# A change to a kernel

A Trainium2 kernel in raw Bass. Each change is traced through the code before it is run; then its result is given, and at the end why.

## The inputs

The reference program's inputs, by name, type and shape:

~~~text
L0_attn_hidden_states: float32 [8, 512, 128]
L0_attn_Wq: float32 [128, 128]
L0_attn_bq: float32 [128]
L0_attn_Wk: float32 [128, 128]
L0_attn_bk: float32 [128]
L0_attn_Wv: float32 [128, 128]
L0_attn_bv: float32 [128]
L0_attn_Wo: float32 [128, 128]
L0_attn_bo: float32 [128]
L0_attn_lambda_q1: float32 [16]
L0_attn_lambda_k1: float32 [16]
L0_attn_lambda_q2: float32 [16]
L0_attn_lambda_k2: float32 [16]
L0_attn_ln_w: float32 [128]
L0_attn_ln_b: float32 [128]
L0_ffn_W1: float32 [8, 128, 512]
L0_ffn_b1: float32 [8, 512]
L0_ffn_W2: float32 [8, 512, 128]
L0_ffn_b2: float32 [8, 128]
~~~

## The kernel

This version passes the check below. Parts that the changes do not touch are left out, as marked.

~~~python
import concourse.bass as bass
from concourse import mybir
from contextlib import ExitStack
F32 = mybir.dt.float32
BF16 = mybir.dt.bfloat16
I32 = mybir.dt.int32
ALU = mybir.AluOpType
ACT = mybir.ActivationFunctionType
AX = mybir.AxisListType
P = 128
B, S, D = 8, 512, 128
HEADS, HD = 8, 16
HALF = HEADS // 2
C = S // P
NT = B * C
EXP = 8
FF = 4 * D
FC = FF // P
FT = NT + (EXP * (P - 1)) // P
LAM_INIT = 0.8
OUT_SCALE = 1.0 - LAM_INIT
EPS = 1e-5
SCALE = 1.0 / HD ** 0.5
PARTS = 3
Q_PART = [0, 1, 2, 0, 1, 0]
K_PART = [0, 0, 0, 1, 1, 2]
MAX_ROW = len(Q_PART) * HD
KROWS = MAX_ROW + PARTS
VW = 32
XB = 3
STK = 3
PR = 8
T_B2, T_W1, T_B1 = 0, D, D + FF
TW = D + FF + FC
WB = 2
def schedule():
    steps = []
    def at(time, *step):
        steps.append((time, len(steps), step))
    for b in range(B):
        at(-30 + 0.5 * b if b < XB else -21 + b, "load_x", b)
        at(-22 if b == 0 else -21 + b, "norm", b)
        qkv = -21.5 if b == 0 else 32 * b - 20
        at(qkv, "transpose_x", b)
        at(qkv + 1 if b else -21.4, "project", b, 0)
        at(qkv + 3 if b else -21.3, "project", b, 1)
        at(32 * b + 12.6 if b >= 2 else qkv + 5 if b else -21.2, "values", b)
        at(qkv + 6 if b else -21.1, "stack", b)
        for n in range(32 * b, 32 * b + 32):
            at(n, "score", n)
            at(n + 40, "exp", n)
            if n % 4 == 3:
                at(n + 43.5, "pv", n // 4)
        at(32 * b + 32.3, "row_max", b)
        for grp in (2 * b, 2 * b + 1):
            at(16 * grp + 60, "copy_o", grp)
            at(16 * grp + 62.2, "turn_o", grp)
        at(32 * b + 80.1, "norm_o", b)
        at(32 * b + 84.3, "turn_z", b)
        at(32 * b + 86.3, "project_o", b)
        at(max(32 * b + 88, 286 + b), "finish", b)
    at(-12, "route")
    at(-11, "scatter")
    f0, pace = 30.0, 5.6
    for f in range(FT):
        t = f0 + pace * f
        at(t - 6, "load_tile", f)
        at(t - 1.1, "turn_tile", f)
        at(t, "hidden", f, 0)
        at(t + 2.2, "hidden", f, 1)
        at(t + 4.6, "down", f)
        at(t + 5.5, "store_tile", f)
    end = f0 + pace * FT
    at(end + 1.5, "gather")
    at(end + 35, "gate")
    return [s for _, _, s in sorted(steps)]
def gated_attention_moe(nc, x, wq, bq, wk, bk, wv, bv, wo, bo, lq1, lk1, lq2, lk2,
                        ln_w, ln_b, w1, b1, w2, b2, out):
    steps = schedule()
    uses = {}
    for s in steps:
        if s[0] in ("transpose_x", "project", "values", "row_max", "turn_o", "turn_z", "project_o",
                    "route", "turn_tile", "down"):
            uses[s] = len(uses) + 1
    x_v = x.rearrange("b (c p) d -> b p c d", p=P)
    out_v = out.rearrange("b (c p) d -> b p c d", p=P)
    sorted_x = nc.dram_tensor("sorted_x", (FT * P, D), F32, kind="Internal").ap()
    sorted_y = nc.dram_tensor("sorted_y", (FT * P, D), F32, kind="Internal").ap()
    ctx = ExitStack()
    with ctx:
        def sb(name, shape, dt=F32):
            return ctx.enter_context(nc.sbuf_tensor(name, shape, dt))
        def bank(name):
            return ctx.enter_context(nc.psum_tensor(name, [P, 512], F32))
        def sem(name):
            return ctx.enter_context(nc.semaphore(name))
        ident = sb("ident", [P, P])
        before = sb("before", [P, P])
# ... lines 99 to 107 left out
        qk_bias = sb("qk_bias", [P, 2])
# ... lines 109 to 122 left out
        table = sb("table", [P, (EXP + 1) * TW])
        w2_sb = sb("w2_sb", [P, (EXP + 1) * FF])
# ... lines 125 to 128 left out
        mv = sb("mv", [P, 2, C, 2])
        var_eps = sb("var_eps", [P, C])
        rstd = sb("rstd", [P, 2, C])
        shift = sb("shift", [P, 2, C])
        xT = sb("xT", [P, 2, S])
        parts = sb("parts", [P, 2, PARTS, S], BF16)
        rest = sb("rest", [P, S])
        qs = sb("qs", [P, STK, HEADS, S], BF16)
        ks = sb("ks", [P, STK, HEADS, S], BF16)
        va = sb("va", [P, 2, C, HALF, VW])
        neg_max = sb("neg_max", [P, 2, HEADS * C])
        max_parts = sb("max_parts", [HEADS * C, PARTS, P], BF16)
        max_rest = sb("max_rest", [HEADS * C, P])
        probs = sb("probs", [P, PR, S])
        oT = sb("oT", [P, 2, S])
        inv_sum = sb("inv_sum", [P, C * HALF])
        attn = sb("attn", [P, 2, C, D])
        stats_o = sb("stats_o", [P, C, 6])
        mv_o = sb("mv_o", [P, C, 2])
# ... lines 148 to 153 left out
        b2_sb = s_sb[:, 0:EXP + 1, :]
# ... lines 155 to 184 left out
        shared = bank("shared")
        consts_ready = sem("consts_ready")
        iota_ready = sem("iota_ready")
        ident_zero = sem("ident_zero")
        dve_consts = sem("dve_consts")
        small_loaded = sem("small_loaded")
        expert_loaded = sem("expert_loaded")
        lam_dots = sem("lam_dots")
        lam_exps = sem("lam_exps")
        folded = sem("folded")
        lnb_ready = sem("lnb_ready")
        table_ready = sem("table_ready")
        x_loaded = [sem(f"x_loaded{b}") for b in range(B)]
        x_reloaded = [sem(f"x_reloaded{b}") for b in range(B)]
# ... lines 199 to 201 left out
        shared_filled = sem("shared_filled")
# ... lines 203 to 206 left out
        mid_ready = sem("mid_ready")
        low_ready = sem("low_ready")
        stacked = [sem(f"stacked{i}") for i in range(STK)]
        parts_sent = sem("parts_sent")
        va_ready = sem("va_ready")
        score_filled = sem("score_filled")
        max_taken = sem("max_taken")
        max_split = sem("max_split")
        max_stacked = sem("max_stacked")
        exp_filled = sem("exp_filled")
        exp_done = sem("exp_done")
        pv_done = sem("pv_done")
        o_copied = sem("o_copied")
        attn_ready = sem("attn_ready")
        stats_o_ready = sem("stats_o_ready")
        z_ready = sem("z_ready")
# ... lines 223 to 244 left out
        def row(ap):
            return ap.rearrange("(a n) -> a n", a=1)
        SMALL = 10
        @block.sync
        def _(sp):
            def load_x(b):
                if b >= XB:
                    sp.wait_ge(xn_ready, b - XB + 1)
                sp.dma_start(xin[:, b % XB, :, :], x_v[b]).then_inc(x_loaded[b], 16)
# ... lines 254 to 257 left out
            sp.dma_start(wo_sb[:, :], wo).then_inc(small_loaded, 16)
            sp.dma_start(bv_sb[:, :], row(bv).to_broadcast([P, D])).then_inc(small_loaded, 16)
            sp.dma_start(bo_sb[:, :], row(bo).to_broadcast([P, D])).then_inc(small_loaded, 16)
            for i, v in enumerate((bq, bk)):
                if True:
                    sp.dma_start(qk_bias[:, i:i + 1], v.rearrange("(h d) -> d h", d=HD),
                                 allow_slow_non_contiguous=True).then_inc(small_loaded, 16)
            sp.dma_start(lnw_sb[:, :], ln_w.rearrange("(p a) -> p a", a=1)).then_inc(small_loaded, 16)
            sp.dma_start(lnb_sb[:, :], ln_b.rearrange("(p a) -> p a", a=1)).then_inc(small_loaded, 16)
            load_x(1)
            load_x(2)
            for s in steps:
                kind = s[0]
                if kind == "load_x" and s[1] >= XB:
                    load_x(s[1])
                elif kind == "stack":
                    b = s[1]
                    sp.wait_ge(low_ready, 2 * b + 2)
                    if b >= STK:
                        sp.wait_ge(exp_done, 32 * (b - STK + 1))
                    for i, (dst, order) in enumerate(((qs, Q_PART), (ks, K_PART))):
                        for blk, part in enumerate(order):
                            sp.dma_start(dst[blk * HD:(blk + 1) * HD, b % STK, :, :],
                                         parts[:, i, part, :]).then_inc(stacked[b % STK], 16)
                elif kind == "row_max":
                    b = s[1]
                    sp.wait_ge(max_split, b + 1)
                    for part in range(PARTS):
                        sp.dma_start(qs[MAX_ROW + part:MAX_ROW + part + 1, b % STK, :, :],
                                     max_parts[:, part, :]).then_inc(max_stacked, 16)
                elif kind == "load_tile":
                    f = s[1]
                    if f == 0:
                        sp.wait_ge(scattered, 16 * NT)
                        sp.wait_ge(texp_ready, 1)
                        sp.wait_ge(table_ready, 1)
# ... lines 294 to 298 left out
                    e = sp.value_load(texp[0:1, f:f + 1], min_val=0, max_val=EXP - 1)
                    sp.dma_start(pair[:, f % WB, :], table[:, bass.ds(e * TW, 2 * TW)]).then_inc(pair_loaded[f % WB], 16)
                elif kind == "store_tile":
                    f = s[1]
# ... lines 303 to 315 left out
        def _(pool):
            chain = [0]
            def link(ins):
                chain[0] += 1
                ins.then_inc(pool_chain, 1)
                pool.wait_ge(pool_chain, chain[0])
            g = nc.gpsimd
            link(g.memset(ident[:, :], 0.0))
            link(g.affine_select(out=ident[:, :], in_=ident[:, :], compare_op=ALU.not_equal, fill=1.0,
                                 base=0, pattern=[[-1, P]], channel_multiplier=1))
            link(g.memset(ones[:, :], 1.0))
            link(g.affine_select(out=before[:, :], in_=ones[:, :], compare_op=ALU.is_gt, fill=0.0,
                                 base=0, pattern=[[1, P]], channel_multiplier=-1))
            g.memset(neg_half[:, :], -0.5).then_inc(consts_ready, 1)
            link(g.iota(iota_i[:, :], pattern=[[1, 40]], base=0, channel_multiplier=0))
            g.tensor_copy(iota[:, :], iota_i[:, :]).then_inc(iota_ready, 1)
            tab = table[:, :].rearrange("p (e w) -> p e w", e=EXP + 1)
            w2v = w2_sb[:, :].rearrange("p (e w) -> p e w", e=EXP + 1)
            def load_experts():
                for e0, n, src in ((0, EXP, 0), (EXP, 1, 0)):
                    pool.dma_start(tab[:, e0:e0 + n, T_W1:T_W1 + FF],
                                   w1[src:src + n].rearrange("e p n -> p e n")).then_inc(expert_loaded, 16)
                    pool.dma_start(b2_sb[:, e0:e0 + n, :].rearrange("p e d -> p (e d)"),
                                   row(b2[src:src + n].rearrange("e d -> (e d)")).to_broadcast([P, n * D])).then_inc(expert_loaded, 16)
                    for e in range(n):
                        pool.dma_start(tab[:, e0 + e, T_B1:T_B1 + FC],
                                       b1[src + e].rearrange("(c p) -> p c", p=P),
                                       allow_slow_non_contiguous=True).then_inc(expert_loaded, 16)
                        pool.dma_start(w2v[:, e0 + e, :].rearrange("p (c n) -> p c n", c=FC),
                                       w2[src + e].rearrange("(c p) n -> p c n", p=P)).then_inc(expert_loaded, 16)
            for s in steps:
                kind = s[0]
                if kind == "norm":
                    b = s[1]
                    if b == 0:
                        pool.wait_ge(consts_ready, 1)
                    pool.wait_ge(stats_ready, b + 1)
                    if b >= 2:
                        pool.wait_ge(xn_ready, b - 1)
                    link(g.tensor_scalar(var_eps[:, :], mv[:, b % 2, :, 1], EPS, None, ALU.add))
                    link(g.tensor_tensor(rstd[:, b % 2, :], var_eps[:, :], neg_half[:, :], ALU.pow))
# ... lines 357 to 359 left out
                elif kind == "project":
                    b, i = s[1:]
                    n = 2 * b + i
                    pool.wait_ge(rest_ready, n + 1)
                    if b >= 1:
                        pool.wait_ge(stacked[(b - 1) % STK], 12 * 16 * ((b - 1) // STK + 1))
                    g.tensor_copy(parts[:, i, 1, :], rest[:, :]).then_inc(mid_ready, 1)
                    pool.wait_ge(mid_ready, n + 1)
                    g.tensor_tensor(parts[:, i, 2, :], rest[:, :], parts[:, i, 1, :],
                                    ALU.subtract).then_inc(low_ready, 1)
                    if n == 1:
                        load_experts()
                elif kind == "norm_o":
                    b = s[1]
                    pool.wait_ge(stats_o_ready, b + 1)
                    if b >= 1:
                        pool.wait_ge(shared_filled, uses[("turn_z", b - 1)] + 1)
                    link(g.tensor_scalar(var_eps_o[:, :], mv_o[:, :, 1], EPS, None, ALU.add))
                    link(g.tensor_tensor(rstd_o[:, :], var_eps_o[:, :], neg_half[:, :], ALU.pow))
# ... lines 379 to 384 left out
                elif kind == "route":
                    g.memset(xs[:, :, :], 0.0).then_inc(ident_zero, 1)
                    pool.wait_ge(ident_zero, 1)
                    pool.dma_start(sorted_x.rearrange("(f p) d -> p f d", p=P),
                                   xs[:, 0:1, :].to_broadcast([P, FT, D])).then_inc(sorted_zeroed, 16)
                elif kind == "scatter":
                    pool.wait_ge(sorted_zeroed, 16)
                    pool.wait_ge(slots_ready, 1)
                    pool.wait_ge(xn_ready, B)
                    for t in range(NT):
                        pool.indirect_dma_start(
                            sorted_x, bass.IndirectOffsetOnAxis(ap=slot[:, t:t + 1], axis=0),
                            xn[:, t, :], None).then_inc(scattered, 16)
                elif kind == "gather":
                    for i in range(2):
                        pool.wait_ge(y_stored[i], 16 * len(range(i, FT, 2)))
                    pool.wait_ge(scattered, 16 * NT)
                    for t in range(NT):
                        pool.indirect_dma_start(
# ... lines 404 to 406 left out
        def _(act):
            a = nc.scalar
            act.dma_start(lams[:, 0, :], row(lq1).to_broadcast([P, HD])).then_inc(lam_dots, 16)
            act.dma_start(lams[:, 1, :], row(lq2).to_broadcast([P, HD])).then_inc(lam_dots, 16)
            act.dma_start(lams[:, 2, :], row(lk1).to_broadcast([P, HD])).then_inc(lam_dots, 16)
            act.dma_start(lams[:, 3, :], row(lk2).to_broadcast([P, HD])).then_inc(lam_dots, 16)
            act.wait_ge(lam_dots, 65)
            a.activation(lam_exp[:, :], lam_dot[:, :], ACT.Exp).then_inc(lam_exps, 1)
            for s in steps:
                kind = s[0]
                if kind == "norm":
                    b = s[1]
                    act.wait_ge(rstd_ready, b + 1)
                    for c in range(C):
                        last = a.activation(xn[:, C * b + c, :], xin[:, b % XB, c, :], ACT.Identity,
                                            bias=shift[:, b % 2, c:c + 1], scale=rstd[:, b % 2, c:c + 1])
                    last.then_inc(xn_ready, 1)
                elif kind == "project":
                    b, i = s[1:]
                    act.wait_ge(shared_filled, uses[s] + 1)
                    if b >= 1:
                        act.wait_ge(stacked[(b - 1) % STK], 12 * 16 * ((b - 1) // STK + 1))
                    a.activation(parts[:, i, 0, :], shared[:, :], ACT.Identity,
                                 bias=qk_bias[:, i:i + 1]).then_inc(high_ready, 1)
                elif kind == "exp":
                    n = s[1]
                    act.wait_ge(exp_filled, n + 1)
                    if n >= PR:
                        act.wait_ge(pv_done, (n - PR) // 4 + 1)
# ... lines 436 to 448 left out
                elif kind == "hidden" and s[2] == 0:
                    f = s[1]
                    act.wait_ge(hid_filled[0], f + 1)
                    if f >= 2:
                        act.wait_ge(shared_filled, uses[("down", f - 2)] + 1)
                    for c in range(FC):
                        last = a.activation(hT[:, f % 2, c, :], hid_bank[0][:, c * P:(c + 1) * P], ACT.Relu,
                                            bias=pair[:, f % WB, T_B1 + c:T_B1 + c + 1])
                    last.then_inc(hid_ready[0], 1)
                elif kind == "gate":
                    for half in range(2):
                        for b in range(B // 2 * half, B // 2 * (half + 1)):
                            act.wait_ge(gathered[b], 16 * C)
                        part = yg[:, NT // 2 * half:NT // 2 * (half + 1), :]
                        a.activation(part, part, ACT.Silu, scale=0.5).then_inc(gate_ready, 1)
        @block.vector
        def _(dve):
            v = nc.vector
            chain = [0]
            def link(ins):
                chain[0] += 1
                ins.then_inc(dve_chain, 1)
                dve.wait_ge(dve_chain, chain[0])
            for i in range(STK):
                v.memset(ks[MAX_ROW:KROWS, i, :, :], 1.0)
            v.memset(zeros, 0.0)
            link(v.memset(va[:, :, :, :, HD:VW], 0.0))
            v.memset(va[:, :, :, :, HD:HD + 1], 1.0).then_inc(dve_consts, 1)
            def fold():
                dve.wait_ge(lam_dots, 64)
                link(v.tensor_tensor(lam_prod[:, :, :], lams[:, 0:2, :], lams[:, 2:4, :], ALU.mult))
# ... lines 480 to 488 left out
                v.scalar_tensor_tensor(wv_eff[:, :], wv_sb[:, w:2 * w], neg_lam[:, 0:1], wv_sb[:, 0:w],
                                       ALU.mult, ALU.add)
                v.scalar_tensor_tensor(bv_eff[:, :], bv_sb[:, w:2 * w], neg_lam[:, 0:1], bv_sb[:, 0:w],
                                       ALU.mult, ALU.add)
                link(v.tensor_scalar(wo_eff[:, :], wo_sb[:, :], lnw_sb[:, 0:1], OUT_SCALE, ALU.mult, ALU.mult))
                dve.wait_ge(consts_ready, 1)
                v.tensor_scalar(lnb_wide[:, :], ones[:, :], lnb_sb[:, 0:1], OUT_SCALE,
                                ALU.mult, ALU.mult).then_inc(folded, 1)
                dve.wait_ge(shared_filled, 1)
                link(v.tensor_tensor(bo_eff[:, :], shared[:, 0:D], bo_sb[:, :], ALU.add))
                v.memset(v01[:, 0:1], 0.0).then_inc(shared_free, 1)
            def build_table():
                dve.wait_ge(expert_loaded, 16 * (4 + 2 * (EXP + 1)))
                tab = table[:, :].rearrange("p (e w) -> p e w", e=EXP + 1)
                b2v = b2_sb
                v.tensor_copy(tab[:, EXP, T_B2:T_B2 + D], b2v[:, EXP, :])
                v.tensor_tensor(tab[:, 0:EXP, T_B2:T_B2 + D], b2v[:, 0:EXP, :], b2v[:, 1:EXP + 1, :],
                                ALU.add).then_inc(table_ready, 1)
            def route(use):
                dve.wait_ge(xn_ready, B)
                dve.wait_ge(iota_ready, 1)
# ... lines 510 to 551 left out
            for s in steps:
# ... lines 553 to 568 left out
                elif kind == "transpose_x":
                    b = s[1]
                    dve.wait_ge(shared_filled, uses[s] + 1)
                    if b >= 2:
                        dve.wait_ge(shared_filled, uses[("values", b - 2)] + 1)
                    v.tensor_copy(xT[:, b % 2, :], shared[:, :]).then_inc(xT_ready, 1)
                elif kind == "project":
                    b, i = s[1:]
                    dve.wait_ge(high_ready, 2 * b + i + 1)
                    if b + i >= 1:
                        dve.wait_ge(low_ready, 2 * b + i)
                    v.scalar_tensor_tensor(rest[:, :], shared[:, :], qk_bias[:, i:i + 1], parts[:, i, 0, :],
                                           ALU.add, ALU.subtract).then_inc(rest_ready, 1)
                elif kind == "values":
                    b = s[1]
                    dve.wait_ge(shared_filled, uses[s] + 1)
                    if b >= 2:
                        dve.wait_ge(pv_done, 8 * (b - 1))
                    w = HALF * HD
                    v.tensor_tensor(va[:, b % 2, :, :, 0:HD],
                                    shared[:, 0:C * w].rearrange("p (c i d) -> p c i d", c=C, d=HD),
                                    bv_eff[:, :].rearrange("p (i d) -> p i d", d=HD).unsqueeze(1)
                                    .to_broadcast([P, C, HALF, HD]), ALU.add).then_inc(va_ready, 1)
                elif kind == "score":
                    n = s[1]
                    b, col = divmod(n, HEADS * C)
                    dve.wait_ge(score_filled, n + 1)
                    if col == 0 and b >= 2:
                        dve.wait_ge(max_split, b - 1)
                    v.tensor_reduce(neg_max[:, b % 2, col:col + 1], score_bank[n % 2][:, :], AX.X, ALU.max,
                                    negate=True).then_inc(max_taken, 1)
                elif kind == "row_max":
                    b = s[1]
                    dve.wait_ge(shared_filled, uses[s] + 1)
                    if b >= 1:
                        dve.wait_ge(max_stacked, 16 * PARTS * b)
                    rows = shared[0:HEADS * C, 0:P]
                    link(v.tensor_copy(max_parts[:, 0, :], rows))
                    link(v.tensor_tensor(max_rest[:, :], rows, max_parts[:, 0, :], ALU.subtract))
                    link(v.tensor_copy(max_parts[:, 1, :], max_rest[:, :]))
                    v.tensor_tensor(max_parts[:, 2, :], max_rest[:, :], max_parts[:, 1, :],
                                    ALU.subtract).then_inc(max_split, 1)
                elif kind == "turn_o":
                    grp = s[1]
                    b, g2 = divmod(grp, 2)
                    dve.wait_ge(shared_filled, uses[s] + 1)
                    if grp >= 4:
                        dve.wait_ge(z_ready, b - 1)
                    o4 = shared[:, :].rearrange("p (c i w) -> p c i w", c=C, w=VW)
                    link(v.reciprocal(inv_sum[:, :], shared[:, :].rearrange("p (n w) -> p n w", w=VW)[:, :, HD]))
                    v.tensor_tensor(attn[:, b % 2, :, g2 * HALF * HD:(g2 + 1) * HALF * HD]
                                    .rearrange("p c (i d) -> p c i d", d=HD), o4[:, :, :, 0:HD],
                                    inv_sum[:, :].rearrange("p (c i) -> p c i", c=C).unsqueeze(3)
                                    .to_broadcast([P, C, HALF, HD]), ALU.mult).then_inc(attn_ready, 1)
                elif kind == "norm_o":
                    b = s[1]
# ... lines 625 to 641 left out
                elif kind == "turn_tile":
# ... lines 643 to 664 left out
                elif kind == "finish":
                    b = s[1]
                    dve.wait_ge(gate_ready, 1 if b < B // 2 else 2)
                    dve.wait_ge(x_reloaded[b], 16)
                    dve.wait_ge(s_ready, b + 1)
# ... lines 670 to 674 left out
        def _(pe):
            t = nc.tensor
            def free(use):
                pe.wait_ge(shared_free_of(use - 1)[0], shared_free_of(use - 1)[1])
            reader = {0: (shared_free, 1)}
            for s, use in uses.items():
                kind = s[0]
                reader[use] = {
                    "transpose_x": lambda: (xT_ready, s[1] + 1),
                    "project": lambda: (rest_ready, 2 * s[1] + s[2] + 1),
                    "values": lambda: (va_ready, s[1] + 1),
                    "row_max": lambda: (max_split, s[1] + 1),
                    "turn_o": lambda: (attn_ready, s[1] + 1),
                    "turn_z": lambda: (zT_ready, s[1] + 1),
                    "project_o": lambda: (s_ready, s[1] + 1),
                    "route": lambda: (shared_free, 2),
                    "turn_tile": lambda: (xsT_ready, s[1] + 1),
                    "down": lambda: (y_ready, s[1] + 1),
                }[kind]()
            def shared_free_of(use):
                return reader[use]
            pe.wait_ge(folded, 1)
            pe.wait_ge(consts_ready, 1)
            t.matmul(shared[:, 0:D], lnb_wide[:, :], wo_sb[:, :], start=True, stop=True).then_inc(shared_filled, 1)
            expert = [None] * FT
            for s in steps:
                kind = s[0]
                if kind == "transpose_x":
                    b = s[1]
                    pe.wait_ge(xn_ready, b + 1)
                    free(uses[s])
                    for c in range(C):
                        last = t.transpose(shared[:, c * P:(c + 1) * P], xn[:, C * b + c, :], ident[:, :])
                    last.then_inc(shared_filled, 1)
                elif kind == "project":
# ... lines 710 to 712 left out
                    free(uses[s])
                    t.matmul(shared[:, :], wqk[:, i, :], xT[:, b % 2, :], start=True, stop=True).then_inc(shared_filled, 1)
                elif kind == "values":
                    b = s[1]
                    free(uses[s])
                    w = HALF * HD
                    for c in range(C):
                        last = t.matmul(shared[:, c * w:(c + 1) * w], xT[:, b % 2, c * P:(c + 1) * P], wv_eff[:, :],
                                        start=True, stop=True)
                    last.then_inc(shared_filled, 1)
                elif kind == "score":
                    n = s[1]
                    b, col = divmod(n, HEADS * C)
                    hh, c = divmod(col, C)
                    if col == 0:
                        pe.wait_ge(stacked[b % STK], 12 * 16 * (b // STK + 1))
                    if n >= 2:
                        pe.wait_ge(max_taken, n - 1)
                    t.matmul(score_bank[n % 2][:, :], qs[0:MAX_ROW, b % STK, hh, c * P:(c + 1) * P],
                             ks[0:MAX_ROW, b % STK, hh, :], start=True, stop=True).then_inc(score_filled, 1)
                elif kind == "row_max":
                    b = s[1]
                    pe.wait_ge(max_taken, HEADS * C * (b + 1))
                    free(uses[s])
                    t.transpose(shared[0:HEADS * C, 0:P], neg_max[:, b % 2, :], ident[:, :]).then_inc(shared_filled, 1)
                elif kind == "exp":
                    n = s[1]
                    b, r = divmod(n, HEADS * C)
                    g2, r = divmod(r, C * HALF)
                    kc, i = divmod(r, HALF)
                    hh = g2 * HALF + i
                    if n % (HEADS * C) == 0:
                        pe.wait_ge(max_stacked, 16 * PARTS * (b + 1))
                        if b == 0:
                            pe.wait_ge(dve_consts, 1)
                    if n >= 2:
                        pe.wait_ge(exp_done, n - 1)
                    t.matmul(exp_bank[n % 2][:, :], ks[0:KROWS, b % STK, hh, kc * P:(kc + 1) * P],
                             qs[0:KROWS, b % STK, hh, :], start=True, stop=True).then_inc(exp_filled, 1)
                elif kind == "pv":
                    n4 = s[1]
                    grp, kc = divmod(n4, C)
                    b = grp // 2
                    pe.wait_ge(exp_done, 4 * n4 + 4)
                    if n4 % (2 * C) == 0:
                        pe.wait_ge(va_ready, b + 1)
                    if kc == 0 and grp >= 1:
                        pe.wait_ge(o_copied, grp)
                    for i in range(HALF):
                        last = t.matmul(pv_bank[VW * i:VW * (i + 1), :], va[:, b % 2, kc, i, :],
                                        probs[:, (4 * n4 + i) % PR, :], start=(kc == 0), stop=(kc == C - 1))
                    last.then_inc(pv_done, 1)
                elif kind == "turn_o":
                    grp = s[1]
                    pe.wait_ge(o_copied, grp + 1)
                    free(uses[s])
                    for c in range(C):
# ... lines 770 to 789 left out
                elif kind == "turn_tile":
# ... lines 791 to 817 left out
_INS = ["L0_attn_hidden_states", "L0_attn_Wq", "L0_attn_bq", "L0_attn_Wk", "L0_attn_bk", "L0_attn_Wv", "L0_attn_bv",
        "L0_attn_Wo", "L0_attn_bo", "L0_attn_lambda_q1", "L0_attn_lambda_k1", "L0_attn_lambda_q2",
        "L0_attn_lambda_k2", "L0_attn_ln_w", "L0_attn_ln_b", "L0_ffn_W1", "L0_ffn_b1", "L0_ffn_W2", "L0_ffn_b2"]
_OUTS = [((8, 512, 128), "float32")]
def kernel(**inputs):
# ... lines 823 to 828 left out
    for name in _INS:
        a = _np.ascontiguousarray(inputs[name])
        arrays[f"in_{name}_dram"] = a
        args.append(nc.dram_tensor(f"in_{name}_dram", a.shape, _mybir.dt.from_np(a.dtype), kind="ExternalInput").ap())
    for i, (shape, dtype) in enumerate(_OUTS):
        dt = _mybir.dt.from_np(_np.dtype(dtype))
        args.append(nc.dram_tensor(f"out_{i}_dram", shape, dt, kind="ExternalOutput").ap())
# ... lines 836 to 839 left out
~~~

## The check

Each version is built for the chip and then run in the instruction-level simulator with its race detector on. The run must end, and the outputs must be finite and agree with the reference within bounds. A version can fail by a data race, a semaphore race, a deadlock, NaN or inf, wrong values, a read of memory that it has not written, or a refusal by the build. The simulator fills memory that was never written with NaN and refuses most reads of bytes that still belong to an earlier tile.

## Change 1, to the kernel above

~~~diff
--- before.py
+++ after.py
@@ -32,6 +32,8 @@
 PR = 8
 T_B2, T_W1, T_B1 = 0, D, D + FF
 TW = D + FF + FC
+LAG = 24
+FFN_FIRST, FFN_PACE = 60.0, 4.6
 WB = 2
 def schedule():
     steps = []
@@ -40,47 +42,51 @@
     for b in range(B):
         at(-30 + 0.5 * b if b < XB else -21 + b, "load_x", b)
         at(-22 if b == 0 else -21 + b, "norm", b)
-        qkv = -21.5 if b == 0 else 32 * b - 20
+        qkv = -21.5 if b == 0 else 32 * b - 24
         at(qkv, "transpose_x", b)
-        at(qkv + 1 if b else -21.4, "project", b, 0)
-        at(qkv + 3 if b else -21.3, "project", b, 1)
-        at(32 * b + 12.6 if b >= 2 else qkv + 5 if b else -21.2, "values", b)
-        at(qkv + 6 if b else -21.1, "stack", b)
+        at(qkv + 3 if b else -21.4, "project", b, 0)
+        at(qkv + 7 if b else -21.3, "project", b, 1)
+        at(32 * b + LAG - 27.8 if b else -21.2, "values", b)
+        at(qkv + 12.5 if b else -21.1, "stack", b)
         for n in range(32 * b, 32 * b + 32):
             at(n, "score", n)
-            at(n + 40, "exp", n)
+            at(n + LAG, "exp", n)
             if n % 4 == 3:
-                at(n + 43.5, "pv", n // 4)
-        at(32 * b + 32.3, "row_max", b)
+                at(n + LAG + 3.5, "pv", n // 4)
         for grp in (2 * b, 2 * b + 1):
-            at(16 * grp + 60, "copy_o", grp)
-            at(16 * grp + 62.2, "turn_o", grp)
-        at(32 * b + 80.1, "norm_o", b)
-        at(32 * b + 84.3, "turn_z", b)
-        at(32 * b + 86.3, "project_o", b)
-        at(max(32 * b + 88, 286 + b), "finish", b)
+            at(16 * grp + 15.5, "split_max", grp)
+            at(16 * grp + 17.6, "turn_max", grp)
+            at(16 * grp + LAG + 20, "copy_o", grp)
+            at(16 * grp + LAG + 22.2, "turn_o", grp)
+        at(32 * b + LAG + 39.5, "norm_o", b)
+        at(32 * b + LAG + 46.3, "turn_z", b)
+        at(32 * b + LAG + 49.3, "project_o", b)
+    at(-12.5, "b1")
     at(-12, "route")
     at(-11, "scatter")
-    f0, pace = 30.0, 5.6
+    f0, pace = FFN_FIRST, FFN_PACE
     for f in range(FT):
         t = f0 + pace * f
-        at(t - 6, "load_tile", f)
-        at(t - 1.1, "turn_tile", f)
+        at(t - 1.5 * pace, "load_tile", f)
+        at(t - 0.25 * pace, "turn_tile", f)
         at(t, "hidden", f, 0)
-        at(t + 2.2, "hidden", f, 1)
-        at(t + 4.6, "down", f)
-        at(t + 5.5, "store_tile", f)
-    end = f0 + pace * FT
-    at(end + 1.5, "gather")
-    at(end + 35, "gate")
+        at(t + 0.45 * pace, "hidden", f, 1)
+        at(t + 1.15 * pace, "down", f)
+        at(t + 1.3 * pace, "store_tile", f)
+    end = f0 + pace * (FT + 0.5)
+    at(end, "gather")
+    gate = end + 38
+    at(gate, "gate")
+    for b in range(B):
+        at(max(32 * b + LAG + 55, gate + 1 + b), "finish", b)
     return [s for _, _, s in sorted(steps)]
 def gated_attention_moe(nc, x, wq, bq, wk, bk, wv, bv, wo, bo, lq1, lk1, lq2, lk2,
                         ln_w, ln_b, w1, b1, w2, b2, out):
     steps = schedule()
     uses = {}
     for s in steps:
-        if s[0] in ("transpose_x", "project", "values", "row_max", "turn_o", "turn_z", "project_o",
-                    "route", "turn_tile", "down"):
+        if s[0] in ("transpose_x", "project", "values", "turn_max", "turn_o", "turn_z", "project_o",
+                    "route", "b1", "turn_tile", "down"):
             uses[s] = len(uses) + 1
     x_v = x.rearrange("b (c p) d -> b p c d", p=P)
     out_v = out.rearrange("b (c p) d -> b p c d", p=P)
@@ -132,13 +138,17 @@
         shift = sb("shift", [P, 2, C])
         xT = sb("xT", [P, 2, S])
         parts = sb("parts", [P, 2, PARTS, S], BF16)
-        rest = sb("rest", [P, S])
+        rest = sb("rest", [P, 2, S])
         qs = sb("qs", [P, STK, HEADS, S], BF16)
         ks = sb("ks", [P, STK, HEADS, S], BF16)
         va = sb("va", [P, 2, C, HALF, VW])
         neg_max = sb("neg_max", [P, 2, HEADS * C])
-        max_parts = sb("max_parts", [HEADS * C, PARTS, P], BF16)
-        max_rest = sb("max_rest", [HEADS * C, P])
+        max_parts = sb("max_parts", [P, 2, PARTS, 16], BF16)
+        max_rest = sb("max_rest", [P, 2, 16])
+        max_rows = sb("max_rows", [PARTS * 16, 2, P], BF16)
+        ident_bf = sb("ident_bf", [P, P], BF16)
+        ones_bf = sb("ones_bf", [PARTS, S], BF16)
+        b1_rows = sb("b1_rows", [EXP * FC, P])
         probs = sb("probs", [P, PR, S])
         oT = sb("oT", [P, 2, S])
         inv_sum = sb("inv_sum", [P, C * HALF])
@@ -189,6 +199,7 @@
         dve_consts = sem("dve_consts")
         small_loaded = sem("small_loaded")
         expert_loaded = sem("expert_loaded")
+        b1_loaded = sem("b1_loaded")
         lam_dots = sem("lam_dots")
         lam_exps = sem("lam_exps")
         folded = sem("folded")
@@ -212,7 +223,10 @@
         score_filled = sem("score_filled")
         max_taken = sem("max_taken")
         max_split = sem("max_split")
+        max_turned = sem("max_turned")
         max_stacked = sem("max_stacked")
+        b1_ready = sem("b1_ready")
+        ones_stacked = sem("ones_stacked")
         exp_filled = sem("exp_filled")
         exp_done = sem("exp_done")
         pv_done = sem("pv_done")
@@ -266,6 +280,10 @@
             sp.dma_start(lnb_sb[:, :], ln_b.rearrange("(p a) -> p a", a=1)).then_inc(small_loaded, 16)
             load_x(1)
             load_x(2)
+            sp.wait_ge(dve_consts, 1)
+            for i in range(STK):
+                sp.dma_start(ks[MAX_ROW:KROWS, i, :, :],
+                             ones_bf[:, :].unsqueeze(1).to_broadcast([PARTS, HEADS, S])).then_inc(ones_stacked, 16)
             for s in steps:
                 kind = s[0]
                 if kind == "load_x" and s[1] >= XB:
@@ -279,12 +297,12 @@
                         for blk, part in enumerate(order):
                             sp.dma_start(dst[blk * HD:(blk + 1) * HD, b % STK, :, :],
                                          parts[:, i, part, :]).then_inc(stacked[b % STK], 16)
-                elif kind == "row_max":
-                    b = s[1]
-                    sp.wait_ge(max_split, b + 1)
-                    for part in range(PARTS):
-                        sp.dma_start(qs[MAX_ROW + part:MAX_ROW + part + 1, b % STK, :, :],
-                                     max_parts[:, part, :]).then_inc(max_stacked, 16)
+                elif kind == "turn_max":
+                    grp = s[1]
+                    b, g2 = divmod(grp, 2)
+                    sp.wait_ge(max_turned, grp + 1)
+                    sp.dma_start(qs[MAX_ROW:KROWS, b % STK, g2 * HALF:(g2 + 1) * HALF, :],
+                                 max_rows[:, g2, :]).then_inc(max_stacked, 16)
                 elif kind == "load_tile":
                     f = s[1]
                     if f == 0:
@@ -329,20 +347,6 @@
             g.memset(neg_half[:, :], -0.5).then_inc(consts_ready, 1)
             link(g.iota(iota_i[:, :], pattern=[[1, 40]], base=0, channel_multiplier=0))
             g.tensor_copy(iota[:, :], iota_i[:, :]).then_inc(iota_ready, 1)
-            tab = table[:, :].rearrange("p (e w) -> p e w", e=EXP + 1)
-            w2v = w2_sb[:, :].rearrange("p (e w) -> p e w", e=EXP + 1)
-            def load_experts():
-                for e0, n, src in ((0, EXP, 0), (EXP, 1, 0)):
-                    pool.dma_start(tab[:, e0:e0 + n, T_W1:T_W1 + FF],
-                                   w1[src:src + n].rearrange("e p n -> p e n")).then_inc(expert_loaded, 16)
-                    pool.dma_start(b2_sb[:, e0:e0 + n, :].rearrange("p e d -> p (e d)"),
-                                   row(b2[src:src + n].rearrange("e d -> (e d)")).to_broadcast([P, n * D])).then_inc(expert_loaded, 16)
-                    for e in range(n):
-                        pool.dma_start(tab[:, e0 + e, T_B1:T_B1 + FC],
-                                       b1[src + e].rearrange("(c p) -> p c", p=P),
-                                       allow_slow_non_contiguous=True).then_inc(expert_loaded, 16)
-                        pool.dma_start(w2v[:, e0 + e, :].rearrange("p (c n) -> p c n", c=FC),
-                                       w2[src + e].rearrange("(c p) n -> p c n", p=P)).then_inc(expert_loaded, 16)
             for s in steps:
                 kind = s[0]
                 if kind == "norm":
@@ -363,12 +367,10 @@
                     pool.wait_ge(rest_ready, n + 1)
                     if b >= 1:
                         pool.wait_ge(stacked[(b - 1) % STK], 12 * 16 * ((b - 1) // STK + 1))
-                    g.tensor_copy(parts[:, i, 1, :], rest[:, :]).then_inc(mid_ready, 1)
+                    g.tensor_copy(parts[:, i, 1, :], rest[:, i, :]).then_inc(mid_ready, 1)
                     pool.wait_ge(mid_ready, n + 1)
-                    g.tensor_tensor(parts[:, i, 2, :], rest[:, :], parts[:, i, 1, :],
+                    g.tensor_tensor(parts[:, i, 2, :], rest[:, i, :], parts[:, i, 1, :],
                                     ALU.subtract).then_inc(low_ready, 1)
-                    if n == 1:
-                        load_experts()
                 elif kind == "norm_o":
                     b = s[1]
                     pool.wait_ge(stats_o_ready, b + 1)
@@ -410,6 +412,15 @@
             act.dma_start(lams[:, 1, :], row(lq2).to_broadcast([P, HD])).then_inc(lam_dots, 16)
             act.dma_start(lams[:, 2, :], row(lk1).to_broadcast([P, HD])).then_inc(lam_dots, 16)
             act.dma_start(lams[:, 3, :], row(lk2).to_broadcast([P, HD])).then_inc(lam_dots, 16)
+            tab = table[:, :].rearrange("p (e w) -> p e w", e=EXP + 1)
+            act.dma_start(b1_rows[:, :], b1.rearrange("e (c p) -> (e c) p", p=P)).then_inc(b1_loaded, 16)
+            for e0, n in ((0, EXP), (EXP, 1)):
+                act.dma_start(b2_sb[:, e0:e0 + n, :].rearrange("p e d -> p (e d)"),
+                              row(b2[0:n].rearrange("e d -> (e d)")).to_broadcast([P, n * D])).then_inc(expert_loaded, 16)
+                act.dma_start(tab[:, e0:e0 + n, T_W1:T_W1 + FF],
+                              w1[0:n].rearrange("e p n -> p e n")).then_inc(expert_loaded, 16)
+                act.dma_start(w2_sb[:, e0 * FF:(e0 + n) * FF].rearrange("p (m n) -> p m n", n=D),
+                              w2[0:n].rearrange("e (c p) n -> p (e c) n", p=P)).then_inc(expert_loaded, 16)
             act.wait_ge(lam_dots, 65)
             a.activation(lam_exp[:, :], lam_dot[:, :], ACT.Exp).then_inc(lam_exps, 1)
             for s in steps:
@@ -469,8 +480,7 @@
                 chain[0] += 1
                 ins.then_inc(dve_chain, 1)
                 dve.wait_ge(dve_chain, chain[0])
-            for i in range(STK):
-                v.memset(ks[MAX_ROW:KROWS, i, :, :], 1.0)
+            v.memset(ones_bf[:, :], 1.0)
             v.memset(zeros, 0.0)
             link(v.memset(va[:, :, :, :, HD:VW], 0.0))
             v.memset(va[:, :, :, :, HD:HD + 1], 1.0).then_inc(dve_consts, 1)
@@ -492,13 +502,14 @@
                                        ALU.mult, ALU.add)
                 link(v.tensor_scalar(wo_eff[:, :], wo_sb[:, :], lnw_sb[:, 0:1], OUT_SCALE, ALU.mult, ALU.mult))
                 dve.wait_ge(consts_ready, 1)
+                v.tensor_copy(ident_bf[:, :], ident[:, :])
                 v.tensor_scalar(lnb_wide[:, :], ones[:, :], lnb_sb[:, 0:1], OUT_SCALE,
                                 ALU.mult, ALU.mult).then_inc(folded, 1)
                 dve.wait_ge(shared_filled, 1)
                 link(v.tensor_tensor(bo_eff[:, :], shared[:, 0:D], bo_sb[:, :], ALU.add))
                 v.memset(v01[:, 0:1], 0.0).then_inc(shared_free, 1)
             def build_table():
-                dve.wait_ge(expert_loaded, 16 * (4 + 2 * (EXP + 1)))
+                dve.wait_ge(expert_loaded, 16 * 6)
                 tab = table[:, :].rearrange("p (e w) -> p e w", e=EXP + 1)
                 b2v = b2_sb
                 v.tensor_copy(tab[:, EXP, T_B2:T_B2 + D], b2v[:, EXP, :])
@@ -575,9 +586,9 @@
                 elif kind == "project":
                     b, i = s[1:]
                     dve.wait_ge(high_ready, 2 * b + i + 1)
-                    if b + i >= 1:
-                        dve.wait_ge(low_ready, 2 * b + i)
-                    v.scalar_tensor_tensor(rest[:, :], shared[:, :], qk_bias[:, i:i + 1], parts[:, i, 0, :],
+                    if b >= 1:
+                        dve.wait_ge(low_ready, 2 * b + i - 1)
+                    v.scalar_tensor_tensor(rest[:, i, :], shared[:, :], qk_bias[:, i:i + 1], parts[:, i, 0, :],
                                            ALU.add, ALU.subtract).then_inc(rest_ready, 1)
                 elif kind == "values":
                     b = s[1]
@@ -594,20 +605,33 @@
                     b, col = divmod(n, HEADS * C)
                     dve.wait_ge(score_filled, n + 1)
                     if col == 0 and b >= 2:
-                        dve.wait_ge(max_split, b - 1)
+                        dve.wait_ge(max_split, 2 * (b - 1))
                     v.tensor_reduce(neg_max[:, b % 2, col:col + 1], score_bank[n % 2][:, :], AX.X, ALU.max,
                                     negate=True).then_inc(max_taken, 1)
-                elif kind == "row_max":
-                    b = s[1]
+                elif kind == "split_max":
+                    grp = s[1]
+                    b, g2 = divmod(grp, 2)
+                    dve.wait_ge(max_taken, 16 * (grp + 1))
+                    if grp >= 2:
+                        dve.wait_ge(shared_filled, uses[("turn_max", grp - 2)] + 1)
+                    part = [max_parts[:, g2, j, :] for j in range(PARTS)]
+                    whole = neg_max[:, b % 2, 16 * g2:16 * g2 + 16]
+                    link(v.tensor_copy(part[0], whole))
+                    link(v.tensor_tensor(max_rest[:, g2, :], whole, part[0], ALU.subtract))
+                    link(v.tensor_copy(part[1], max_rest[:, g2, :]))
+                    v.tensor_tensor(part[2], max_rest[:, g2, :], part[1], ALU.subtract).then_inc(max_split, 1)
+                elif kind == "turn_max":
+                    grp = s[1]
                     dve.wait_ge(shared_filled, uses[s] + 1)
-                    if b >= 1:
-                        dve.wait_ge(max_stacked, 16 * PARTS * b)
-                    rows = shared[0:HEADS * C, 0:P]
-                    link(v.tensor_copy(max_parts[:, 0, :], rows))
-                    link(v.tensor_tensor(max_rest[:, :], rows, max_parts[:, 0, :], ALU.subtract))
-                    link(v.tensor_copy(max_parts[:, 1, :], max_rest[:, :]))
-                    v.tensor_tensor(max_parts[:, 2, :], max_rest[:, :], max_parts[:, 1, :],
-                                    ALU.subtract).then_inc(max_split, 1)
+                    if grp >= 2:
+                        dve.wait_ge(max_stacked, 16 * (grp - 1))
+                    v.tensor_copy(max_rows[:, grp % 2, :], shared[0:PARTS * 16, 0:P // 2].bitcast(BF16)).then_inc(max_turned, 1)
+                elif kind == "b1":
+                    dve.wait_ge(shared_filled, uses[s] + 1)
+                    tab = table[:, :].rearrange("p (e w) -> p e w", e=EXP + 1)
+                    rows = shared[:, 0:EXP * FC].rearrange("p (e c) -> p e c", c=FC)
+                    v.tensor_copy(tab[:, 0:EXP, T_B1:T_B1 + FC], rows)
+                    v.tensor_copy(tab[:, EXP, T_B1:T_B1 + FC], rows[:, 0, :]).then_inc(b1_ready, 1)
                 elif kind == "turn_o":
                     grp = s[1]
                     b, g2 = divmod(grp, 2)
@@ -683,7 +707,8 @@
                     "transpose_x": lambda: (xT_ready, s[1] + 1),
                     "project": lambda: (rest_ready, 2 * s[1] + s[2] + 1),
                     "values": lambda: (va_ready, s[1] + 1),
-                    "row_max": lambda: (max_split, s[1] + 1),
+                    "turn_max": lambda: (max_turned, s[1] + 1),
+                    "b1": lambda: (b1_ready, 1),
                     "turn_o": lambda: (attn_ready, s[1] + 1),
                     "turn_z": lambda: (zT_ready, s[1] + 1),
                     "project_o": lambda: (s_ready, s[1] + 1),
@@ -730,21 +755,27 @@
                         pe.wait_ge(max_taken, n - 1)
                     t.matmul(score_bank[n % 2][:, :], qs[0:MAX_ROW, b % STK, hh, c * P:(c + 1) * P],
                              ks[0:MAX_ROW, b % STK, hh, :], start=True, stop=True).then_inc(score_filled, 1)
-                elif kind == "row_max":
-                    b = s[1]
-                    pe.wait_ge(max_taken, HEADS * C * (b + 1))
-                    free(uses[s])
-                    t.transpose(shared[0:HEADS * C, 0:P], neg_max[:, b % 2, :], ident[:, :]).then_inc(shared_filled, 1)
+                elif kind == "turn_max":
+                    grp = s[1]
+                    pe.wait_ge(max_split, grp + 1)
+                    free(uses[s])
+                    t.transpose(shared[0:PARTS * 16, 0:P // 2].bitcast(BF16),
+                                max_parts[:, grp % 2, :, :].rearrange("p j n -> p (j n)"),
+                                ident_bf[:, :]).then_inc(shared_filled, 1)
+                elif kind == "b1":
+                    pe.wait_ge(b1_loaded, 16)
+                    free(uses[s])
+                    t.transpose(shared[:, 0:EXP * FC], b1_rows[:, :], ident[0:EXP * FC, 0:EXP * FC]).then_inc(shared_filled, 1)
                 elif kind == "exp":
                     n = s[1]
                     b, r = divmod(n, HEADS * C)
                     g2, r = divmod(r, C * HALF)
                     kc, i = divmod(r, HALF)
                     hh = g2 * HALF + i
-                    if n % (HEADS * C) == 0:
-                        pe.wait_ge(max_stacked, 16 * PARTS * (b + 1))
-                        if b == 0:
-                            pe.wait_ge(dve_consts, 1)
+                    if n % 16 == 0:
+                        pe.wait_ge(max_stacked, 16 * (n // 16 + 1))
+                        if n == 0:
+                            pe.wait_ge(ones_stacked, 16 * STK)
                     if n >= 2:
                         pe.wait_ge(exp_done, n - 1)
                     t.matmul(exp_bank[n % 2][:, :], ks[0:KROWS, b % STK, hh, kc * P:(kc + 1) * P],
~~~

### Trace

**Step 1. The hunks in order.**
- Constants: `LAG = 24`, `FFN_FIRST, FFN_PACE = 60.0, 4.6`.
- `schedule()`: new times; `row_max` becomes `split_max` and `turn_max` per 16 scores; `b1` is added; `finish` moves.
- `uses`: `turn_max` and `b1` become tenants of bank `shared`.
- SBUF: `rest` doubled, `max_parts`/`max_rest` reshaped; `max_rows`, `ident_bf`, `ones_bf`, `b1_rows` new.
- Semaphores: `b1_loaded`, `max_turned`, `b1_ready`, `ones_stacked`.
- SP: ones go to `ks` rows 96..98 by DMA; one max DMA per group.
- Pool: `load_experts` removed; `rest` indexed by `i`.
- ACT: `b1_rows` and six expert DMAs.
- DVE: `ones_bf`, `ident_bf`, the new expert count, a looser `rest` wait, split, turn, b1.
- PE: reader table, bf16 transpose, b1 transpose, `exp` waits.

**Step 2. Maximum path, layout.** Group 0 takes `neg_max[:, 0, 0:16]`, four heads times four chunks. The linked split fills `max_parts[:, 0, j, :]`, 3 × 16 columns. PE transposes [128, 48] with the full `ident_bf` into `shared[0:48, 0:64].bitcast(BF16)`, which is [48, 128] bf16. The Trainium skill's PSUM page says transposes write the input dtype uncast, in paired half-words; unit step, even length and a start on a 4-byte boundary put each element at its own address. Row `16*j + 4*i + c` is copied to `max_rows`. The destination `qs[96:99, slot, 4*g2:4*g2+4, :]` holds 3 × 2048 elements, and the source 48 × 128, both 6144. Flat order gives part j, head i, query 128c+p, the order that `exp` reads. The layout holds.

**Step 3. Can `max_stacked` be met by the wrong DMA?** The DMA page warns that two in-flight DMAs on one semaphore mix. PE waits 16 before exp 0 (time 24), and only later (33.6) transposes group 1, so DMA 1 cannot be issued until DMA 0 is complete. In general, exp of group grp-1 stands at 16grp+8 and `turn_max` grp at 16grp+17.6. For grp = 2, DVE waits 16, already full. For grp = 15, PE needs 256 before exp 240. PE program order keeps these DMAs from mixing.

**Step 4. Slot reuse on the maximum path.** `max_parts[:, g2]` is rewritten after `shared_filled` covers the transpose of grp-2. `max_rows` waits `16 * (grp - 1)`, which is DMAs 0..grp-2. At batch 2, the first score waits `max_split` 2, both batch-0 groups. For batch 3, `qs` slot 0 gets its maxima after SP's stack wait `exp_done` 32, which covers every batch-0 reader. No overlap is left.

**Step 5. Who writes the ones and the identity first?** `ones_bf` is memset ahead of the DVE instruction that raises `dve_consts`; the PSUM page calls that queue strict FIFO. SP waits it, then issues three DMAs of [3, 8, 512], and PE waits 48 on `ones_stacked`. The stack DMAs touch rows 0..95 only, so the ones survive. PE lost its own `dve_consts` wait, but `pv` still waits `va_ready`, raised by a later DVE instruction. `ident_bf` follows `consts_ready` and precedes the `folded` increment that PE awaits. Both are written before their first read.

**Step 6. Is the `rest` wait too loose?** For b = 1, i = 0, DVE waits `low_ready` 1: Pool finished (0,0), the former user of `rest[:, 0]`. For (1,1) it waits 2; for (7,1) it waits 14, the count through (6,1). At b = 0 both halves are fresh. The parts buffers remain held by the full `stacked` count.

**Step 7. Expert loads.** Two trips of three DMAs raise `expert_loaded` to 96, equal to `16 * 6`. W2 maps (e c) to consecutive 128-column blocks, matching FF = 4 × 128. `b1_rows` is [32, 128]; with a 32 × 32 identity the output is [128, 32], viewed as (e, c). `b1_loaded` has one DMA and a wait of 16. The call of `build_table` is left out (`route` and `fold` partly too), so its position against `b1` cannot be read. The `b1` step sits at -12.5 on DVE, before `route`, and `load_tile` 0 awaits `table_ready` and `texp_ready`, though the latter's increment is not printed. `b2_sb` aliases `s_sb`; its DMAs have no printed earlier tenant, and the first `project_o` is at 73.3.

**Step 8. Does `shared` deadlock?** PE's first uses are transpose_x 0, project, project, values 0, then b1, route. The b1 transpose waits `va_ready` 1; route waits `b1_ready` 1. Every use names its predecessor's reader, and the lambdas are called at once, so late binding does not arise. PE and reader walk the same sorted list.

**Step 9. Do waits point at later steps?**
- Values b at 32b-3.8 waits `pv_done` 8(b-1); its last pv is at 32b-5.5.
- Exp 8 (32) needs pv 0 (30.5); exp 12 (36) needs pv 1 (34.5).
- pv first of a group (16grp+30.5) needs copy_o grp-1 (16grp+28).
- Stack b at 32b-11.5 precedes score 32b.
- turn_z at 32b+70.3 follows norm_o at 32b+63.5.
- Finish 7 at 303 follows project_o 7 at 297.3; the gather at 241.7 follows the last store at about 240.8.

**Step 10. FFN order did change.** `load_tile` f is at t-6.9, while `down` f-2 is at t-3.91; formerly down came first. If SP's unprinted wait at lines 294 to 298 needs `down` f-2, SP stalls across a span of 3 units. Can that close a cycle? An SP step in the span would have to feed a consumer also in the span. `turn_max` feeds exp 6.4 later, stack feeds score 11.5 later, and tile f-1 was issued earlier at t-11.5. Store f-4 precedes the load. No cycle forms. Also hidden (f+1, 0) now precedes down f: `hT[:, f % 2]` alternates and ACT waits down f-2 before reuse. The other half's buffer is left out, but hidden (f+1, 1) at t+6.67 follows down f at t+5.29.

**Step 11. Space and operands.** Growth is 2048-576-384+512+256+1024+512 = 3392 bytes per partition; the total cannot be formed. No PSUM bank is added. GpSimd touches no PSUM, and the ACT loads neither cast nor transpose. The 3-partition and 48-partition DMA sides each step partitions in dim 0 as written.

**Step 12. Forecast.** No fault was followed to a failure. Remaining doubt lies in the unprinted FFN waits and the unformed space total. The riskiest new access is the `max_rows` DMA into `qs[MAX_ROW:KROWS, ...]` read by exp; `pe.wait_ge(max_stacked, 16 * (n // 16 + 1))` closes it. The version is expected to pass.

Verdict before the run: it passes the check (chance of passing: 75 in 100).

### Result

The version passed the check.

## Why change 1 passed

A near version deadlocked:

~~~text
DeadlockException: Deadlock detected!
simulate(): machine quiescent with 47 timeline(s) still parked — deadlock:
  core 0 I-1281: parked on SemWait { wait: SyncWait { sync_type: semaphore, id: 155, ant_name: Some("stats_o_ready"), wait_mode: sem_ge_imm, wait_value: Some(1), wait_reg: None }, receive_overhead_ns: 35 }
  core 0 I-162: parked on SemWait { wait: SyncWait { sync_type: semaphore, id: 168, ant_name: Some("xsT_ready"), wait_mode: sem_ge_imm, wait_value: Some(1), wait_reg: None }, receive_overhead_ns: 0 }
[cut]
~~~

From that version to this one:

~~~diff
--- before.py
+++ after.py
@@ -47,5 +47,5 @@
         at(qkv + 3 if b else -21.4, "project", b, 0)
         at(qkv + 7 if b else -21.3, "project", b, 1)
-        at(qkv + 11 if b else -21.2, "values", b)
+        at(32 * b + LAG - 27.8 if b else -21.2, "values", b)
         at(qkv + 12.5 if b else -21.1, "stack", b)
         for n in range(32 * b, 32 * b + 32):
~~~

The easiest break was the `values` step. For b >= 2 the DVE holds on `dve.wait_ge(pv_done, 8 * (b - 1))` before overwriting `va[:, b % 2]`. That wait sits in DVE's program order, ahead of every later score reduction.

In the near version `qkv + 11` put values 2 at 51, while the eighth pv (n = 31) stands at 31 + 24 + 3.5 = 58.5. DVE reduces score 51 and stops. PE can issue scores 52 and 53, but score 54 needs `max_taken` 53, which only the stopped DVE can raise. PE therefore never reaches that pv: a cycle.

The parked waits fit: `stats_o_ready` 1 belongs to norm_o 0 at 63.5, and `xsT_ready` 1 follows turn_tile 0 at 58.85, both past the stall. They are likely downstream; the two cycle waits are not in the printed part of the message.

`at(32 * b + LAG - 27.8 if b else -21.2, "values", b)` gives 32b - 3.8, later than the last needed pv at 32b - 5.5. The earlier kernel had 32b + 12.6 against 32b + 10.5. The rule comes from the code: an in-order engine's wait must not precede work that its producer needs to reach the increment.

On a chip. No chip run of this version is shown, and a pass in the simulator leaves that open.

The trace in hindsight. The forecast was right. Step 9 decided it: "Values b at 32b-3.8 waits `pv_done` 8(b-1); its last pv is at 32b-5.5" is the order whose reversal hung the near version. It did not follow the stall through `max_taken`, and step 12 named a different riskiest access. The pass settles, for the simulator, the doubts of steps 7, 10 and 11 about `build_table`, SP's wait before `load_tile` and the space total; those rested on left-out lines.

To carry over. When steps on in-order engines are retimed, compare each wait's place with its producer's place, and check whether the producer's engine must pass a step that needs the waiting engine first.
